# A change to a kernel

A Trainium2 kernel in Tile for eight cores. Each change is traced through the code before it is run; then its result is given, and at the end why.

## The inputs

From the reference program:

~~~python
kernel_name = 'mk_sandwich_d2_jaxref_r4_d745db'
~~~

The reference program's inputs, by name, type and shape, before any split over the cores:

~~~text
L0_attn_x: bfloat16 [4, 1024, 256]
L0_attn_wq: bfloat16 [256, 256]
L0_attn_bq: bfloat16 [256]
L0_attn_wk: bfloat16 [256, 256]
L0_attn_bk: bfloat16 [256]
L0_attn_wv: bfloat16 [256, 256]
L0_attn_bv: bfloat16 [256]
L0_attn_wo: bfloat16 [256, 256]
L0_attn_bo: bfloat16 [256]
L0_ffn_sg_w: bfloat16 [512, 256]
L0_ffn_su_w: bfloat16 [512, 256]
L0_ffn_sd_w: bfloat16 [256, 512]
L0_ffn_router_w: bfloat16 [8, 256]
L0_ffn_routing_bias: bfloat16 [8]
L0_ffn_wg: bfloat16 [8, 512, 256]
L0_ffn_wu: bfloat16 [8, 512, 256]
L0_ffn_wd: bfloat16 [8, 256, 512]
L1_attn_Wq: bfloat16 [256, 256]
L1_attn_bq: bfloat16 [256]
L1_attn_Wk: bfloat16 [256, 64]
L1_attn_bk: bfloat16 [64]
L1_attn_Wv: bfloat16 [256, 64]
L1_attn_bv: bfloat16 [64]
L1_attn_Wo: bfloat16 [256, 256]
L1_attn_bo: bfloat16 [256]
L1_ffn_gate_w: bfloat16 [8, 256]
L1_ffn_W1: bfloat16 [8, 384, 256]
L1_ffn_W2: bfloat16 [8, 256, 192]
L1_ffn_Ws1: bfloat16 [768, 256]
L1_ffn_Ws2: bfloat16 [256, 384]
~~~

## The kernel

This version passes the check below.

~~~python
import concourse.bass as bass
import concourse.tile as tile
from concourse import mybir
from concourse.masks import make_identity
BF = mybir.dt.bfloat16
F32 = mybir.dt.float32
ALU = mybir.AluOpType
ACT = mybir.ActivationFunctionType
AX = mybir.AxisListType
RG = [list(range(8))]
SHIFT = 160.0
def input_shard_spec():
    r8 = ("core_a", "core_b", "hbm")
    r4 = ("core_a", "core_b")
    return {
        "L0_attn_x": (None, r8, None),
        "L0_ffn_wg": (r8, None, None),
        "L0_ffn_wu": (r8, None, None),
        "L0_ffn_wd": (r8, None, None),
        "L0_ffn_sg_w": (r4, "hbm"),
        "L0_ffn_su_w": (r4, "hbm"),
        "L0_ffn_sd_w": ("hbm", r4),
        "L1_ffn_W1": (r8, None, None),
        "L1_ffn_W2": (r8, None, None),
    }
def kernel(tc, ins, outs):
    nc = tc.nc
    out = outs[0]
    with tc.sbuf_pool(name="cst", bufs=1) as cst, tc.sbuf_pool(name="wk", bufs=2) as wk, tc.sbuf_pool(
        name="wk3", bufs=3
    ) as wk3, tc.sbuf_pool(name="wk8", bufs=7) as wk8, tc.psum_pool(name="psc", bufs=1) as psc, tc.psum_pool(name="pgen", bufs=2) as pgen, tc.psum_pool(
        name="pacc", bufs=1
    ) as pacc, tc.psum_pool(name="pav", bufs=1) as pav:
        def ct(shape, dt, name):
            return cst.tile(shape, dt, name=name)
        with tc.manual_schedule():
            emit(tc, nc, ins, out, cst, wk, wk3, wk8, psc, pgen, pacc, pav)
def emit(tc, nc, ins, out, cst, wk, wk3, wk8, psc, pgen, pacc, pav):
    def ct(shape, dt, name):
        return cst.tile(shape, dt, name=name)
    kp = "(k p) n -> p k n"
    DMA = nc.sync.dma_start
    x0 = ct([128, 4, 256], BF, "x0")
    wkv = ct([128, 2, 512], BF, "wkv")
    bkvr = ct([1, 512], BF, "bkvr")
    bqr = ct([1, 256], BF, "bqr")
    bor = ct([1, 256], BF, "bor")
    wq0 = ct([128, 2, 256], BF, "wq0")
    wo0 = ct([128, 2, 256], BF, "wo0")
    for b in range(4):
        (nc.sync if b % 2 == 0 else nc.scalar).dma_start(out=x0[:, b, :], in_=ins["L0_attn_x"][b, :, :])
    nc.scalar.dma_start(out=wkv[:, :, 0:256], in_=ins["L0_attn_wk"][:, :].rearrange(kp, p=128))
    DMA(out=wkv[:, :, 256:512], in_=ins["L0_attn_wv"][:, :].rearrange(kp, p=128))
    row = "(o n) -> o n"
    DMA(out=bkvr[:, 0:256], in_=ins["L0_attn_bk"][:].rearrange(row, o=1))
    DMA(out=bkvr[:, 256:512], in_=ins["L0_attn_bv"][:].rearrange(row, o=1))
    DMA(out=wq0[:], in_=ins["L0_attn_wq"][:, :].rearrange(kp, p=128))
    DMA(out=bqr[:], in_=ins["L0_attn_bq"][:].rearrange(row, o=1))
    sgu = ct([128, 3, 128], BF, "sgu")
    wg = ct([128, 4, 256], BF, "wg")
    wu = ct([128, 4, 256], BF, "wu")
    wd = ct([128, 2, 512], BF, "wd")
    DMA(out=sgu[:, 0, :], in_=ins["L0_ffn_sg_w"][:, :])
    DMA(out=sgu[:, 1, :], in_=ins["L0_ffn_su_w"][:, :])
    DMA(out=sgu[:, 2, :], in_=ins["L0_ffn_sd_w"][:, :])
    DMA(out=wg[:], in_=ins["L0_ffn_wg"][0, :, :].rearrange(kp, p=128))
    DMA(out=wu[:], in_=ins["L0_ffn_wu"][0, :, :].rearrange(kp, p=128))
    DMA(out=wd[:], in_=ins["L0_ffn_wd"][0, :, :].rearrange(kp, p=128))
    DMA(out=wo0[:], in_=ins["L0_attn_wo"][:, :].rearrange(kp, p=128))
    DMA(out=bor[:], in_=ins["L0_attn_bo"][:].rearrange(row, o=1))
    rw = ct([8, 256], BF, "rw")
    rb = ct([128, 8], BF, "rb")
    gw = ct([8, 256], BF, "gw")
    DMA(out=rw[:], in_=ins["L0_ffn_router_w"][:, :])
    DMA(out=rb[:], in_=ins["L0_ffn_routing_bias"][:].partition_broadcast(128))
    DMA(out=gw[:], in_=ins["L1_ffn_gate_w"][:, :])
    wq1r = ct([128, 2, 256], BF, "wq1r")
    wk1r = ct([128, 2, 64], BF, "wk1r")
    wv1 = ct([128, 2, 64], BF, "wv1")
    wo1 = ct([128, 2, 256], BF, "wo1")
    bo1 = ct([128, 256], BF, "bo1")
    bv1 = ct([128, 64], BF, "bv1")
    brq = ct([4, 4, 32], BF, "brq")
    brk = ct([1, 4, 32], BF, "brk")
    def loads1():
        DMA(out=wq1r[:], in_=ins["L1_attn_Wq"][:, :].rearrange(kp, p=128))
        DMA(out=wk1r[:], in_=ins["L1_attn_Wk"][:, :].rearrange(kp, p=128))
        DMA(out=wv1[:], in_=ins["L1_attn_Wv"][:, :].rearrange(kp, p=128))
        DMA(out=brq[:, :, 0:16], in_=ins["L1_attn_bq"][:].rearrange("(h g d) -> g h d", h=4, g=4))
        DMA(out=brk[0:1, :, 0:16], in_=ins["L1_attn_bk"][:].rearrange("(o h d) -> o h d", o=1, h=4))
        DMA(out=wo1[:], in_=ins["L1_attn_Wo"][:, :].rearrange(kp, p=128))
        DMA(out=bo1[:], in_=ins["L1_attn_bo"][:].partition_broadcast(128))
        DMA(out=bv1[:], in_=ins["L1_attn_bv"][:].partition_broadcast(128))
    nhalf = ct([128, 1], F32, "nhalf")
    nc.gpsimd.memset(nhalf[:], -0.5)
    ident = ct([128, 128], BF, "ident")
    make_identity(nc, ident[:])
    ones = ct([1, 512], BF, "ones")
    nc.vector.memset(ones[:], 1.0)
    identf = ct([128, 128], F32, "identf")
    nc.vector.tensor_copy(identf[:], ident[:])
    mask = ct([128, 8], F32, "mask")
    with nc.allow_low_precision("0/1 mask"):
        nc.vector.reduce_sum(mask[:], ident[:].rearrange("p (h e) -> p h e", e=16), axis=AX.X)
    nc.vector.memset(brq[:], 0.0)
    nc.vector.memset(brk[:], 0.0)
    nc.vector.memset(brq[:, :, 16:17], -SHIFT)
    nc.vector.memset(brk[:, :, 16:17], 1.0)
    loads1()
    wo0f = ct([128, 2, 256], F32, "wo0f")
    wq1 = ct([128, 2, 4, 4, 32], BF, "wq1")
    wk1 = ct([128, 2, 4, 32], BF, "wk1")
    def gen(dt=F32, n=512):
        return pgen.tile([128, n], dt, name="gen")
    big = psc.tile([128, 4, 512], F32, name="sc")
    def hop(n):
        for _ in range(n):
            yield
    def transp(dst, src, np_=128):
        nc.tensor.transpose(dst, src, ident[0:np_, 0:np_])
    def copy(act, o, s):
        if act:
            nc.scalar.copy(o, s)
        else:
            nc.vector.tensor_copy(o, s)
    def stats(src):
        st = wk8.tile([128, 6], F32, name="st")
        mv = wk8.tile([128, 2], F32, name="mv")
        ve = wk8.tile([128, 1], F32, name="ve")
        rs = wk8.tile([128, 1], F32, name="rs")
        nc.vector.bn_stats(st[:], src)
        nc.vector.bn_aggr(mv[:], st[:])
        nc.gpsimd.tensor_scalar(ve[:], mv[:, 1:2], 1e-5, 1.0, ALU.add, ALU.mult)
        nc.gpsimd.tensor_tensor(rs[:], ve[:], nhalf[:], ALU.pow)
        return mv, rs
    def ln_tile(dst, src, mv, rs):
        nc.vector.tensor_scalar(dst, src, mv[:, 0:1], rs[:], ALU.subtract, ALU.mult)
    def drain(g):
        for _ in g:
            pass
    def seq(*gs):
        for g in gs:
            yield from g
    def par(main, *sides):
        acc = [0.0] * len(sides)
        live = [True] * len(sides)
        for _ in main:
            for k, (g, rate) in enumerate(sides):
                acc[k] += rate
                while live[k] and acc[k] >= 1:
                    acc[k] -= 1
                    live[k] = next(g, "end") != "end"
            yield
        gs = [g for (g, _), l in zip(sides, live) if l]
        while gs:
            gs = [g for g in gs if next(g, "end") != "end"]
            yield
    warm = gen()
    for k in range(30):
        nc.tensor.matmul(warm[:, 0:128], ident[:], ident[:], start=True, stop=True)
    xT0 = ct([128, 2, 512], BF, "xT0")
    kvc = ct([128, 4, 2, 17], F32, "kvc")
    qT0 = ct([128, 2, 512], F32, "qT0")
    ln0 = [stats(x0[:, b, :]) for b in range(4)]
    def l0_in(b):
        xn = wk3.tile([128, 256], BF, name="xn")
        ln_tile(xn[:], x0[:, b, :], *ln0[b])
        tp = gen(BF, 1024)
        for kk in range(2):
            transp(tp[:, kk * 128 : kk * 128 + 128], xn[:, kk * 128 : kk * 128 + 128])
        copy(
            b % 2,
            xT0[:, :, b * 128 : b * 128 + 128],
            tp[:, 0:256].rearrange("p (k t) -> p k t", k=2),
        )
    def l0_kv(p):
        for i in range(2):
            b = 2 * p + i
            for kk in range(2):
                nc.tensor.matmul(
                    big[:, b, :], xT0[:, kk, b * 128 : b * 128 + 128], wkv[:, kk, :], start=kk == 0, stop=False
                )
            nc.tensor.matmul(big[:, b, :], ones[:, 0:128], bkvr[:], start=False, stop=True)
        bs = slice(2 * p, 2 * p + 2)
        kf = wk.tile([128, 2, 256], BF, name="kf")
        vf = wk.tile([128, 2, 2, 129], BF, name="vf")
        mn = wk.tile([128, 2, 256], F32, name="wb")
        ex = wk.tile([128, 2, 256], F32, name="wb1")
        nc.gpsimd.memset(vf[:, :, :, 128:129], 1.0)
        nc.scalar.activation(mn[:], big[:, bs, 0:256], ACT.Relu, scale=-1.0)
        nc.scalar.activation(ex[:], mn[:], ACT.Exp, scale=-1.0)
        nc.scalar.copy(vf[:, :, :, 0:128], big[:, bs, 256:512].rearrange("p b (j n) -> p b j n", j=2))
        nc.vector.scalar_tensor_tensor(kf[:], big[:, bs, 0:256], 0.0, ex[:], ALU.max, ALU.add)
        return kf, vf
    def l0_state(b, kf, vf):
        ps = gen()
        for j in range(2):
            nc.tensor.matmul(
                ps[:, j * 129 : j * 129 + 129],
                kf[:, b % 2, j * 128 : j * 128 + 128],
                vf[:, b % 2, j, :],
                start=j == 0,
                stop=True,
                skip_group_check=True,
            )
        tm = wk.tile([128, 2, 8, 16], F32, name="tm")
        p3 = ps[:, 0:258].rearrange("p (j n) -> p j n", j=2)
        nc.vector.tensor_tensor(
            tm[:],
            p3[:, :, 0:128].rearrange("p j (h e) -> p j h e", e=16),
            mask[:].unsqueeze(1).unsqueeze(3).to_broadcast([128, 2, 8, 16]),
            ALU.mult,
        )
        nc.vector.reduce_sum(kvc[:, b, :, 0:16], tm[:].rearrange("p j h e -> p j e h"), axis=AX.X)
        nc.vector.tensor_copy(kvc[:, b, :, 16], p3[:, :, 128])
    mysh = ct([128, 384], BF, "mysh")
    evsh = ct([128, 8, 384], BF, "evsh")
    myw = [ct([128, 768], BF, "myw%d" % i) for i in range(4)]
    evw = [ct([128, 8, 768], BF, "evw%d" % i) for i in range(4)]
    myl = ct([128, 1280], BF, "myl")
    def w0_share():
        ps = pacc.tile([128, 1024], BF, name="acc")
        for k, a in enumerate((0, 2, 1)):
            transp(ps[:, k * 128 : k * 128 + 128], sgu[:, a, :])
        nc.scalar.copy(mysh[:, 0:256], ps[:, 0:256])
        nc.scalar.mul(mysh[:, 256:384], ps[:, 256:384], 0.5)
    def w0_expert(i):
        ps = (pav if i % 2 == 0 else pacc).tile([128, 1024], BF, name="av" if i % 2 == 0 else "acc")
        for kk in range(2):
            ks = slice(kk * 128, kk * 128 + 128)
            transp(ps[:, kk * 128 : kk * 128 + 128], wg[:, i, ks])
            transp(ps[:, 256 + kk * 128 : 384 + kk * 128], wu[:, i, ks])
            transp(ps[:, 512 + kk * 128 : 640 + kk * 128], wd[:, kk, i * 128 : i * 128 + 128])
        copy(i % 2 == 0, myw[i][:], ps[:, 0:768])
    def l0_q(j):
        ps = gen()
        js = slice(j * 128, j * 128 + 128)
        for kk in range(2):
            nc.tensor.matmul(ps[:], wq0[:, kk, js], xT0[:, kk, :], start=kk == 0, stop=False)
        nc.tensor.matmul(ps[:], bqr[:, js], ones[:], start=False, stop=True)
        mq = wk.tile([128, 512], F32, name="wb")
        eq = wk.tile([128, 512], F32, name="wb1")
        nc.scalar.activation(mq[:], ps[:], ACT.Relu, scale=-1.0)
        nc.scalar.activation(eq[:], mq[:], ACT.Exp, scale=-1.0)
        nc.vector.scalar_tensor_tensor(qT0[:, j, :], ps[:], 0.0, eq[:], ALU.max, ALU.add)
    l0_in(0)
    l0_in(1)
    l0_in(2)
    l0_in(3)
    kv0 = l0_kv(0)
    kv1 = l0_kv(1)
    w0_share()
    l0_state(0, *kv0)
    l0_state(1, *kv0)
    w0_expert(0)
    l0_state(2, *kv1)
    l0_state(3, *kv1)
    kva = ct([128, 8, 136], F32, "evl")
    with tc.collective(replica_groups=RG, shared_outs=[kva[:]], sems=1) as cc:
        (rsem,) = cc.sems
        inc = cc.remote_dma_broadcast_einops(
            kva[:], kvc[:].rearrange("p b j e -> p (b j e)"), remote_sem=rsem, repeat="R p f -> S p R f"
        )
        cc.wait_inc(rsem, inc, acquire=[kva[:]])
    def gather(dst, src):
        with tc.collective(replica_groups=RG, shared_outs=[dst[:]], sems=1) as cc:
            (rsem,) = cc.sems
            inc = cc.remote_dma_broadcast_einops(dst[:], src[:], remote_sem=rsem, repeat="R p f -> S p R f")
            cc.wait_inc(rsem, inc, acquire=[dst[:]])
    l0_q(0)
    w0_expert(1)
    l0_q(1)
    w0_expert(2)
    w0_expert(3)
    with tc.collective(
        replica_groups=RG, shared_outs=[evsh[:]] + [e[:] for e in evw], sems=5
    ) as cc:
        incs = []
        for k, (d, s) in enumerate([(evsh, mysh)] + list(zip(evw, myw))):
            incs.append(
                cc.remote_dma_broadcast_einops(
                    d[:], s[:], remote_sem=cc.sems[k], repeat="R p f -> S p R f"
                )
            )
        for k, d in enumerate([evsh] + evw):
            cc.wait_inc(cc.sems[k], incs[k], acquire=[d[:]])
    rwT = ct([128, 2, 8], F32, "rwT")
    gwT = ct([128, 2, 8], F32, "gwT")
    ps = gen(BF, 1024)
    for kk in range(2):
        ks = slice(kk * 128, kk * 128 + 128)
        transp(ps[:, kk * 8 : kk * 8 + 8], rw[:, ks], 8)
        transp(ps[:, 16 + kk * 8 : 24 + kk * 8], gw[:, ks], 8)
    nc.scalar.copy(rwT[:].rearrange("p k e -> p (k e)"), ps[:, 0:16])
    nc.scalar.copy(gwT[:].rearrange("p k e -> p (k e)"), ps[:, 16:32])
    nc.scalar.copy(wo0f[:], wo0[:])
    xr = ct([128, 4, 256], F32, "xr")
    xT = ct([128, 2, 512], BF, "xT")
    def chain(b, src, xin, rT, lg_of, act, lag):
        mv1, rs1 = stats(src)
        yield from hop(lag)
        t = wk.tile([128, 256], F32, name="ct")
        nmr = wk.tile([128, 1], F32, name="nmr")
        nc.vector.scalar_tensor_tensor(t[:], src, rs1[:], xin, ALU.mult, ALU.add)
        nc.vector.scalar_tensor_tensor(nmr[:], mv1[:, 0:1], -1.0, rs1[:], ALU.mult, ALU.mult)
        mv2, rs2 = stats(t[:])
        nc.gpsimd.tensor_scalar(xr[:, b, :], t[:], 1.0, nmr[:], ALU.mult, ALU.add)
        yield from hop(lag)
        bt = slice(b * 128, b * 128 + 128)
        if rT is None:
            xf = wk.tile([128, 256], BF, name="xfb")
            ln_tile(xf[:], t[:], mv2, rs2)
            yield from hop(lag)
            ps = gen(BF, 1024)
            for kk in range(2):
                transp(ps[:, kk * 128 : kk * 128 + 128], xf[:, kk * 128 : kk * 128 + 128])
            copy(act, xT[:, :, bt], ps[:, 0:256].rearrange("p (k t) -> p k t", k=2))
            yield from hop(lag)
            return
        xf = wk.tile([128, 256], F32, name="xf")
        ln_tile(xf[:], t[:], mv2, rs2)
        yield from hop(lag)
        ps = gen()
        for kk in range(2):
            nc.tensor.transpose(ps[:, kk * 128 : kk * 128 + 128], xf[:, kk * 128 : kk * 128 + 128], identf[:])
        xTf = wk.tile([128, 2, 128], F32, name="tm")
        nc.vector.tensor_copy(xTf[:], ps[:, 0:256].rearrange("p (k t) -> p k t", k=2))
        nc.gpsimd.tensor_copy(xT[:, :, bt], xTf[:])
        yield from hop(lag)
        ps = gen()
        for kk in range(2):
            nc.tensor.matmul(ps[:, 0:8], xTf[:, kk, :], rT[:, kk, :], start=kk == 0, stop=kk == 1)
        yield from lg_of(b, ps[:, 0:8])
    xw, wbs = {}, {}
    wts0 = [ct([128, 8], BF, "wts%d" % b) for b in range(4)]
    def bcast_w(dst, lhs, act):
        n = len(lhs)
        for q in range(0, n, 4):
            m = min(4, n - q)
            ps = gen()
            for k in range(m):
                nc.tensor.matmul(
                    ps[:, k * 128 : k * 128 + 128], lhs[q + k], ident[:], start=k == 0, stop=True, skip_group_check=True
                )
            copy(act, dst[:, q : q + m, :].rearrange("p e t -> p (e t)"), ps[:, 0 : m * 128])
            yield
    def small(n, dt=F32):
        return wk.tile([128, 8], dt, name=n)
    def route0(act, lag=1):
        def f(b, lp):
            lg, th, pr, pm, m8 = small("lg"), small("th8"), small("pr"), small("pm"), small("m8")
            sm = wk.tile([128, 1], F32, name="sm")
            wts = wts0[b]
            nc.vector.tensor_tensor(lg[:], lp, rb[:], ALU.add)
            nc.scalar.activation(th[:], lg[:], ACT.Tanh, scale=0.5)
            nc.vector.max(m8[:], lg[:])
            yield from hop(lag)
            nc.vector.tensor_scalar(pr[:], th[:], 1.0, None, ALU.add)
            nc.vector.scalar_tensor_tensor(pm[:], lg[:], m8[:, 1:2], pr[:], ALU.is_ge, ALU.mult)
            nc.vector.reduce_sum(sm[:], pm[:], axis=AX.X)
            nc.vector.reciprocal(sm[:], sm[:])
            nc.vector.tensor_scalar(wts[:], pm[:], sm[:], 0.5, ALU.mult, ALU.mult)
            yield
        return f
    def scale_x(b, act):
        wb = wk.tile([128, 8, 128], BF, name="wb")
        yield from bcast_w(wb, [wts0[b][:, e : e + 1].to_broadcast([128, 128]) for e in range(8)], act)
        xw[b] = wk.tile([128, 8, 2, 128], BF, name="xw")
        for e in range(8):
            nc.gpsimd.tensor_tensor(
                xw[b][:, e, :, :],
                xT[:, :, b * 128 : b * 128 + 128],
                wb[:, e : e + 1, :].to_broadcast([128, 2, 128]),
                ALU.mult,
            )
            if e % 2:
                yield
    def route1(act, lag):
        def f(b, lp):
            lg, pr, pm, m8, nm = small("lg"), small("pr"), small("pm"), small("m8"), small("th8")
            sm = wk.tile([128, 1], F32, name="sm")
            wts = small("wts", BF)
            nc.vector.tensor_copy(lg[:], lp)
            nc.vector.max(m8[:], lg[:])
            nc.vector.tensor_scalar(nm[:], lg[:], m8[:, 0:1], None, ALU.subtract)
            nc.scalar.activation(pr[:], nm[:], ACT.Exp)
            yield from hop(lag)
            nc.vector.reduce_sum(sm[:], pr[:], axis=AX.X)
            nc.vector.scalar_tensor_tensor(pm[:], lg[:], m8[:, 1:2], pr[:], ALU.is_ge, ALU.mult)
            nc.vector.reciprocal(sm[:], sm[:])
            nc.vector.tensor_scalar(wts[:], pm[:], sm[:], 0.5, ALU.mult, ALU.mult)
            wr = wk.tile([128, 8, 64], BF, name="wr")
            nc.gpsimd.tensor_copy(wr[:], wts[:].unsqueeze(2).to_broadcast([128, 8, 64]))
            yield from hop(lag)
            lhs = []
            for p in range(4):
                for k in range(2):
                    lhs.append(wts[:, 2 * p + k : 2 * p + k + 1].to_broadcast([128, 128]))
                lhs.append(wr[:, 2 * p : 2 * p + 2, :].rearrange("p a c -> p (a c)"))
            wbs[b] = wk.tile([128, 12, 128], BF, name="wb1")
            yield from bcast_w(wbs[b], lhs, act)
        return f
    def ffn(units, silu, tiles, acc):
        n = len(units)
        hs = {}
        def gu(t):
            gl, ul, sc, _ = units[t]
            w = len(gl) * 128
            ps = tiles(t)
            first = True
            for side, lst in ((0, gl), (1, ul)):
                for s, (l0, l1, r0, r1) in enumerate(lst):
                    o = ps[:, side * w + s * 128 : side * w + s * 128 + 128]
                    nc.tensor.matmul(o, l0, r0, start=first, stop=False, skip_group_check=True)
                    nc.tensor.matmul(o, l1, r1, start=False, stop=True, skip_group_check=True)
                    first = False
            aa = wk3.tile([128, 256], BF, name="aa")
            hh = wk8.tile([128, 256], BF, name="hh")
            if silu:
                nc.scalar.activation(aa[:, 0:w], ps[:, 0:w], ACT.Silu)
            else:
                th = wk3.tile([128, 256], BF, name="th")
                nc.scalar.activation(th[:, 0:w], ps[:, 0:w], ACT.Tanh, scale=0.5)
                nc.vector.scalar_tensor_tensor(aa[:, 0:w], th[:, 0:w], 1.0, ps[:, 0:w], ALU.add, ALU.mult)
            if sc is not None:
                nc.gpsimd.tensor_tensor(aa[:, 0:w], aa[:, 0:w], sc, ALU.mult)
            if silu:
                nc.vector.scalar_tensor_tensor(hh[:, 0:w], aa[:, 0:w], 2.0, ps[:, w : 2 * w], ALU.mult, ALU.mult)
            else:
                nc.vector.tensor_tensor(hh[:, 0:w], aa[:, 0:w], ps[:, w : 2 * w], ALU.mult)
            hs[t] = hh
        def down(t):
            ds = units[t][3]
            hh = hs.pop(t)
            for s, d in enumerate(ds):
                nc.tensor.matmul(
                    acc[:],
                    hh[:, s * 128 : s * 128 + 128],
                    d,
                    start=(t == 0 and s == 0),
                    stop=(t == n - 1 and s == len(ds) - 1),
                    skip_group_check=True,
                )
        done = 0
        for t in range(n):
            gu(t)
            if t >= min(5, n - 2):
                for _ in range(2):
                    if done < t - 1:
                        down(done)
                        done += 1
            yield
        while done < n:
            down(done)
            done += 1
            yield
    def gen_tiles(t):
        return gen()
    def mix_tiles(t):
        return big[:, t // 2 % 4, :] if t % 2 else gen()
    accs = {}
    def ffn0(b, silu, tiles):
        bt = slice(b * 128, b * 128 + 128)
        x0r = (xT[:, 0, bt], xT[:, 1, bt])
        units = []
        for ip in range(2):
            g, u, d = [], [], []
            for i in (2 * ip, 2 * ip + 1):
                g.append((evsh[:, 2 * i, 0:128], evsh[:, 2 * i + 1, 0:128]) + x0r)
                u.append((evsh[:, 2 * i, 256:384], evsh[:, 2 * i + 1, 256:384]) + x0r)
                d.append(evsh[:, 2 * i : 2 * i + 2, 128:256])
            units.append((g, u, None, d))
        for ip in range(2):
            for e in range(8):
                xe = (xw[b][:, e, 0, :], xw[b][:, e, 1, :])
                g, u, d = [], [], []
                for i in (2 * ip, 2 * ip + 1):
                    W = evw[i]
                    g.append((W[:, e, 0:128], W[:, e, 128:256]) + x0r)
                    u.append((W[:, e, 256:384], W[:, e, 384:512]) + xe)
                    d.append(W[:, e, 512:768])
                units.append((g, u, None, d))
        accs[b] = pacc.tile([128, 256], F32, name="acc")
        yield from ffn(units, silu, tiles, accs[b])
    KV = ct([128, 8, 136], F32, "KV")
    def l0_out(b, act):
        kvs = wk.tile([128, 2, 17], F32, name="kvs")
        nc.vector.reduce_sum(
            kvs[:].rearrange("p j e -> p (j e)"),
            kva[:, :, b * 34 : b * 34 + 34].rearrange("p r f -> p f r"),
            axis=AX.X,
        )
        for j in range(2):
            nc.vector.tensor_tensor(
                KV[:, 2 * b + j, 0:128].rearrange("p (h e) -> p h e", e=16),
                mask[:].unsqueeze(2).to_broadcast([128, 8, 16]),
                kvs[:, j, 0:16].unsqueeze(1).to_broadcast([128, 8, 16]),
                ALU.mult,
            )
        nc.vector.tensor_tensor(
            KV[:, 2 * b : 2 * b + 2, 128:136],
            mask[:].unsqueeze(1).to_broadcast([128, 2, 8]),
            kvs[:, :, 16].unsqueeze(2).to_broadcast([128, 2, 8]),
            ALU.mult,
        )
        yield
        ps = big[:, b, :]
        for j in range(2):
            nc.tensor.matmul(
                ps[:, j * 136 : j * 136 + 136],
                qT0[:, j, b * 128 : b * 128 + 128],
                KV[:, b * 2 + j, :],
                start=j == 0,
                stop=True,
                skip_group_check=True,
            )
        yield
        zz = wk.tile([128, 2, 8], F32, name="zz")
        z = wk.tile([128, 2, 8], F32, name="z")
        pv = ps[:, 0:272].rearrange("p (j f) -> p j f", j=2)
        nc.vector.tensor_scalar(zz[:], pv[:, :, 128:136], 1e-6, None, ALU.add)
        nc.vector.reciprocal(z[:], zz[:])
        att = wk.tile([128, 256], F32, name="mn")
        nc.vector.tensor_tensor(
            att[:].rearrange("p (j h e) -> p j h e", j=2, e=16),
            pv[:, :, 0:128].rearrange("p j (h e) -> p j h e", e=16),
            z[:].unsqueeze(3).to_broadcast([128, 2, 8, 16]),
            ALU.mult,
        )
        yield
        tp = gen()
        for j in range(2):
            nc.tensor.transpose(tp[:, j * 128 : j * 128 + 128], att[:, j * 128 : j * 128 + 128], identf[:])
        aT = wk.tile([128, 256], F32, name="ex")
        copy(act, aT[:], tp[:, 0:256])
        yield
        for j in range(2):
            nc.tensor.matmul(ps[:, 0:256], aT[:, j * 128 : j * 128 + 128], wo0f[:, j, :], start=j == 0, stop=False)
        nc.tensor.matmul(ps[:, 0:256], ones[:, 0:128], bor[:], start=False, stop=True)
        yield
        yield from chain(b, ps[:, 0:256], x0[:, b, :], rwT, route0(act), act, 1)
    bq1T = ct([128, 4], F32, "bq1T")
    bk1T = ct([128, 1], F32, "bk1T")
    s4 = ct([128, 4, 256], F32, "s4")
    kve, q1 = {}, {}
    def att_setup():
        nc.gpsimd.memset(wq1[:], 0.0)
        nc.gpsimd.memset(wk1[:], 0.0)
        for kk in range(2):
            nc.gpsimd.tensor_copy(
                wq1[:, kk, :, :, 0:16], wq1r[:, kk, :].rearrange("p (h g d) -> p g h d", h=4, g=4)
            )
            nc.gpsimd.tensor_copy(wk1[:, kk, :, 0:16], wk1r[:, kk, :].rearrange("p (h d) -> p h d", h=4))
        ps = gen(BF, 1024)
        transp(ps[:, 0:4], brq[:].rearrange("g h d -> g (h d)"), 4)
        transp(ps[:, 4:5], brk[:].rearrange("g h d -> g (h d)"), 1)
        nc.vector.tensor_copy(bq1T[:], ps[:, 0:4])
        nc.vector.tensor_copy(bk1T[:], ps[:, 4:5])
        yield
    def att_pre(b, lag):
        bt = slice(b * 128, b * 128 + 128)
        kvm = wk.tile([128, 196], BF, name="kvm")
        kve[b] = wk.tile([128, 8, 196], BF, name="kve")
        q1[b] = wk.tile([128, 4, 128], BF, name="q1")
        nc.gpsimd.memset(kvm[:, 128:196], 1.0)
        ps = gen()
        for kk in range(2):
            nc.tensor.matmul(
                ps[:, 0:128], wk1[:, kk, :, :].rearrange("p h d -> p (h d)"), xT[:, kk, bt], start=kk == 0, stop=kk == 1, skip_group_check=True
            )
        for kk in range(2):
            nc.tensor.matmul(ps[:, 128:192], xT[:, kk, bt], wv1[:, kk, :], start=False, stop=kk == 1, skip_group_check=True)
        nc.vector.tensor_scalar(kvm[:, 0:128], ps[:, 0:128], bk1T[:, 0:1], None, ALU.add)
        nc.vector.tensor_tensor(
            kvm[:, 128:196].rearrange("p (h e) -> p h e", e=17)[:, :, 0:16],
            ps[:, 128:192].rearrange("p (h d) -> p h d", d=16),
            bv1[:].rearrange("p (h d) -> p h d", d=16),
            ALU.add,
        )
        gather(kve[b], kvm)
        yield
        ps = gen()
        for g in range(4):
            for kk in range(2):
                nc.tensor.matmul(
                    ps[:, g * 128 : g * 128 + 128],
                    wq1[:, kk, g, :, :].rearrange("p h d -> p (h d)"),
                    xT[:, kk, bt],
                    start=(g == 0 and kk == 0),
                    stop=kk == 1,
                    skip_group_check=True,
                )
        nc.vector.tensor_tensor(
            q1[b][:],
            ps[:].rearrange("p (g t) -> p g t", g=4),
            bq1T[:].unsqueeze(2).to_broadcast([128, 4, 128]),
            ALU.add,
        )
        yield
    avs, ats = {}, {}
    def att(b):
        av = avs[b] = pav.tile([128, 512], F32, name="av")
        ees = {}
        def score(t):
            c, hp = t // 2, t % 2
            ps = big[:, :, hp * 256 : hp * 256 + 256]
            for h in range(4):
                hs = slice(32 * h, 32 * h + 32)
                nc.tensor.matmul(
                    ps[:, h, :],
                    kve[b][hs, c, 0:128],
                    q1[b][hs, 2 * hp : 2 * hp + 2, :].rearrange("p g t -> p (g t)"),
                    start=True,
                    stop=True,
                    skip_group_check=True,
                )
            ees[t] = wk3.tile([128, 4, 2, 128], BF, name="ee")
            nc.scalar.activation(ees[t][:].rearrange("p h g t -> p h (g t)"), ps, ACT.Exp, scale=0.25)
        def value(t):
            c, hp = t // 2, t % 2
            ee = ees.pop(t)
            for h in range(4):
                for gi in range(2):
                    o = ((2 * hp + gi) * 4 + h) * 17
                    nc.tensor.matmul(
                        av[:, o : o + 17],
                        ee[:, h, gi, :],
                        kve[b][:, c, 128 + 17 * h : 145 + 17 * h],
                        start=(t == 0 and h == 0 and gi == 0),
                        stop=(c == 7),
                        skip_group_check=True,
                    )
        score(0)
        for t in range(16):
            if t < 15:
                score(t + 1)
            if t:
                value(t - 1)
            yield
        value(15)
        av = avs[b]
        a3 = av[:, 0:272].rearrange("p (n e) -> p n e", e=17)
        rc = wk.tile([128, 16], F32, name="rc")
        nc.vector.reciprocal(rc[:], a3[:, :, 16])
        at = ats[b] = wk.tile([128, 256], BF, name="att")
        nc.vector.tensor_tensor(
            at[:].rearrange("p (n e) -> p n e", e=16),
            a3[:, :, 0:16],
            rc[:].unsqueeze(2).to_broadcast([128, 16, 16]),
            ALU.mult,
        )
    def att_post(b, act, lag):
        yield from hop(lag)
        at = ats[b]
        tp = gen(BF, 1024)
        for j in range(2):
            transp(tp[:, j * 128 : j * 128 + 128], at[:, j * 128 : j * 128 + 128])
        aT = wk.tile([128, 256], BF, name="aT")
        copy(act, aT[:], tp[:, 0:256])
        yield from hop(lag)
        po = gen()
        for j in range(2):
            nc.tensor.matmul(po[:, 0:256], aT[:, j * 128 : j * 128 + 128], wo1[:, j, :], start=j == 0, stop=j == 1)
        nc.vector.tensor_tensor(s4[:, b, :], po[:, 0:256], bo1[:], ALU.add)
        yield
        yield from chain(b, s4[:, b, :], xr[:, b, :], gwT, route1(act, lag), act, lag)
    evl = ct([128, 8, 1280], BF, "evl")
    w1 = ct([128, 3, 256], BF, "wg")
    w2 = ct([128, 2, 256], BF, "wu")
    ws1 = ct([128, 6, 256], BF, "ws1")
    ws2 = ct([128, 2, 384], BF, "wd")
    s1T = ct([128, 2, 768], BF, "s1T")
    s2T = ct([128, 3, 256], BF, "s2T")
    w2t = ct([128, 4, 256], BF, "w2t")
    tails = ct([128, 2, 2, 8, 64], BF, "tails")
    def l1_loads():
        DMA(out=w1[:], in_=ins["L1_ffn_W1"][0, :, :].rearrange(kp, p=128))
        w2src = ins["L1_ffn_W2"][0, :, :].rearrange(kp, p=128)
        DMA(out=w2[:, :, 0:192], in_=w2src)
        DMA(out=w2[:, :, 192:256], in_=w2src[:, :, 128:192])
        DMA(out=ws1[:], in_=ins["L1_ffn_Ws1"][:, :].rearrange(kp, p=128))
        DMA(out=ws2[:], in_=ins["L1_ffn_Ws2"][:, :].rearrange(kp, p=128))
    def l1_weights():
        ps = gen(BF, 1024)
        for kk in range(2):
            ks = slice(kk * 128, kk * 128 + 128)
            o = kk * 128
            transp(ps[:, o : o + 128], w1[:, 0, ks])
            tb = 512 + kk * 128
            transp(ps[:, tb : tb + 128], w1[:, 1, ks])
            transp(ps[:, 256 + o : 384 + o], w1[:, 2, ks])
        nc.scalar.copy(myl[:, 0:256], ps[:, 0:256])
        yt = ps[:, 512:768].rearrange("p (k c) -> p k c", k=2)
        y2 = ps[:, 256:512].rearrange("p (k c) -> p k c", k=2)
        d0 = myl[:, 256:512].rearrange("p (k c) -> p k c", k=2)
        nc.scalar.copy(myl[:, 512:640].rearrange("p (k c) -> p k c", k=2), yt[:, :, 0:64])
        nc.scalar.copy(d0[:, :, 0:64], yt[:, :, 64:128])
        nc.scalar.copy(d0[:, :, 64:128], y2[:, :, 0:64])
        nc.scalar.copy(myl[:, 640:768].rearrange("p (k c) -> p k c", k=2), y2[:, :, 64:128])
        yield
        ps = gen(BF, 1024)
        for hh in range(2):
            transp(ps[:, hh * 128 : hh * 128 + 128], w2[:, hh, 0:128])
            transp(ps[:, 256 + hh * 128 : 384 + hh * 128], w2[:, hh, 128:256])
        nc.scalar.copy(myl[:, 768:1280], ps[:, 0:512])
        gather(evl, myl)
        yield
        for kk in range(2):
            ks = slice(kk * 128, kk * 128 + 128)
            ps = gen(BF, 1024)
            for m in range(6):
                transp(ps[:, m * 128 : m * 128 + 128], ws1[:, m, ks])
            nc.scalar.mul(s1T[:, kk, 0:384], ps[:, 0:384], 0.5)
            nc.scalar.copy(s1T[:, kk, 384:768], ps[:, 384:768])
            yield
        ps = gen(BF, 1024)
        for hh in range(2):
            for m in range(3):
                transp(ps[:, m * 256 + hh * 128 : m * 256 + hh * 128 + 128], ws2[:, hh, m * 128 : m * 128 + 128])
        nc.scalar.copy(s2T[:].rearrange("p m d -> p (m d)"), ps[:, 0:768])
        yield
    def l1_tails():
        for p in range(4):
            nc.gpsimd.tensor_copy(w2t[0:64, p, :], evl[0:64, 2 * p, 1024:1280])
            nc.gpsimd.tensor_copy(w2t[64:128, p, :], evl[64:128, 2 * p + 1, 1024:1280])
            nc.gpsimd.tensor_copy(tails[:, p // 2, p % 2, :, :], evl[:, :, 512 + p * 64 : 576 + p * 64])
            yield
    def ffn1(b, silu, tiles):
        bt = slice(b * 128, b * 128 + 128)
        xr0 = (xT[:, 0, bt], xT[:, 1, bt])
        wb = wbs[b]
        subs = []
        for m in range(3):
            ms = slice(m * 128, m * 128 + 128)
            gs = slice(384 + m * 128, 512 + m * 128)
            subs.append(((s1T[:, 0, gs], s1T[:, 1, gs]) + xr0, (s1T[:, 0, ms], s1T[:, 1, ms]) + xr0, s2T[:, m, :]))
        for p in range(4):
            for t in range(2):
                e = 2 * p + t
                subs.append(
                    (
                        (evl[:, e, 256:384], evl[:, e, 384:512]) + xr0,
                        (evl[:, e, 0:128], evl[:, e, 128:256]) + xr0,
                        evl[:, e, 768:1024],
                    )
                )
            pr = slice(2 * p, 2 * p + 2)
            subs.append(
                (
                    tuple(tails[:, 1, kk, pr, :].rearrange("p a c -> p (a c)") for kk in range(2)) + xr0,
                    tuple(tails[:, 0, kk, pr, :].rearrange("p a c -> p (a c)") for kk in range(2)) + xr0,
                    w2t[:, p, :],
                )
            )
        parts = [(0, 2), (2, 3)] + [(k, k + 2) for k in range(3, 15, 2)]
        units = []
        for a, z in parts:
            sc = None if a < 3 else wb[:, a - 3 : z - 3, :].rearrange("p a t -> p (a t)")
            s = subs[a:z]
            units.append(([k[0] for k in s], [k[1] for k in s], sc, [k[2] for k in s]))
        accs[b] = pacc.tile([128, 256], F32, name="acc")
        yield from ffn(units, silu, tiles, accs[b])
    def out_post(b):
        acc = accs[b]
        mv, rs = stats(acc[:])
        yield
        ys = wk.tile([128, 256], F32, name="ct")
        ob = wk.tile([128, 256], BF, name="ob")
        oall = ct([128, 8, 256], BF, "KV")
        ln_tile(ys[:], acc[:], mv, rs)
        nc.vector.tensor_tensor(ob[:], ys[:], xr[:, b, :], ALU.add)
        gather(oall, ob)
        yield
        DMA(out=out[b, :, :].rearrange("(r p) f -> p r f", p=128), in_=oall[:])
    def post0(b, act, lag):
        yield from hop(lag - 1)
        yield from chain(b, accs[b][:], xr[:, b, :], None, None, act, lag)
        yield from att_pre(b, lag)
    l1_loads()
    drain(par(l0_out(0, True), (l0_out(1, True), 1)))
    drain(scale_x(0, True))
    drain(
        par(
            ffn0(0, True, gen_tiles),
            (seq(par(l0_out(2, True), (l0_out(3, True), 1)), att_setup(), scale_x(1, True)), 1),
        )
    )
    drain(par(ffn0(1, True, mix_tiles), (post0(0, True, 1), 1), (scale_x(2, True), 0.5), (l1_weights(), 0.4)))
    drain(
        par(
            att(0),
            (ffn0(2, False, gen_tiles), 1.2),
            (post0(1, False, 2), 1),
            (scale_x(3, False), 0.5),
            (l1_tails(), 0.25),
        )
    )
    drain(par(att(1), (ffn0(3, False, gen_tiles), 1.2), (post0(2, False, 2), 1), (att_post(0, False, 2), 1.3)))
    drain(
        par(
            att(2),
            (post0(3, False, 2), 1),
            (att_post(1, False, 2), 1.3),
            (seq(ffn1(0, False, gen_tiles), out_post(0)), 0.7),
        )
    )
    drain(par(att(3), (att_post(2, False, 2), 1.3), (seq(ffn1(1, False, gen_tiles), out_post(1)), 0.7)))
    drain(par(att_post(3, True, 1), (ffn1(2, False, gen_tiles), 0.7)))
    drain(par(ffn1(3, True, mix_tiles), (out_post(2), 0.5)))
    drain(out_post(3))
~~~

## The check

Each version is built for the chip and then run in the instruction-level simulator with its race detector on. The run must end, and the outputs must be finite and agree with the reference within bounds. A version can fail by a data race, a semaphore race, a deadlock, NaN or inf, wrong values, a read of memory that it has not written, or a refusal by the build. The simulator fills memory that was never written with NaN and refuses most reads of bytes that still belong to an earlier tile. Tile gives a tile its slot at its first write; tiles of one tag take their slots in the order in which the code first writes them, while other ready work may be reordered; a deadlock over slots is found when the kernel is built.

## Change 1, to the kernel above

~~~diff
--- before.py
+++ after.py
@@ -4,6 +4,7 @@
 from concourse.masks import make_identity
 BF = mybir.dt.bfloat16
 F32 = mybir.dt.float32
+FR = mybir.dt.float32r
 ALU = mybir.AluOpType
 ACT = mybir.ActivationFunctionType
 AX = mybir.AxisListType
@@ -107,7 +108,7 @@
     nc.vector.memset(brq[:, :, 16:17], -SHIFT)
     nc.vector.memset(brk[:, :, 16:17], 1.0)
     loads1()
-    wo0f = ct([128, 2, 256], F32, "wo0f")
+    wo0f = ct([128, 2, 256], FR, "wo0f")
     wq1 = ct([128, 2, 4, 4, 32], BF, "wq1")
     wk1 = ct([128, 2, 4, 32], BF, "wk1")
     def gen(dt=F32, n=512):
@@ -160,7 +161,7 @@
         nc.tensor.matmul(warm[:, 0:128], ident[:], ident[:], start=True, stop=True)
     xT0 = ct([128, 2, 512], BF, "xT0")
     kvc = ct([128, 4, 2, 17], F32, "kvc")
-    qT0 = ct([128, 2, 512], F32, "qT0")
+    qT0 = ct([128, 2, 512], FR, "qT0")
     ln0 = [stats(x0[:, b, :]) for b in range(4)]
     def l0_in(b):
         xn = wk3.tile([128, 256], BF, name="xn")
@@ -482,7 +483,7 @@
                 units.append((g, u, None, d))
         accs[b] = pacc.tile([128, 256], F32, name="acc")
         yield from ffn(units, silu, tiles, accs[b])
-    KV = ct([128, 8, 136], F32, "KV")
+    KV = ct([128, 8, 136], FR, "KV")
     def l0_out(b, act):
         kvs = wk.tile([128, 2, 17], F32, name="kvs")
         nc.vector.reduce_sum(
@@ -531,7 +532,7 @@
         tp = gen()
         for j in range(2):
             nc.tensor.transpose(tp[:, j * 128 : j * 128 + 128], att[:, j * 128 : j * 128 + 128], identf[:])
-        aT = wk.tile([128, 256], F32, name="ex")
+        aT = wk.tile([128, 256], FR, name="ex")
         copy(act, aT[:], tp[:, 0:256])
         yield
         for j in range(2):
@@ -598,11 +599,28 @@
         )
         yield
     avs, ats = {}, {}
-    def att(b):
+    def att(b, quad):
         av = avs[b] = pav.tile([128, 512], F32, name="av")
         ees = {}
         def score(t):
             c, hp = t // 2, t % 2
+            if not quad:
+                ps = big[:, 2 * hp : 2 * hp + 2, :]
+                for i in range(2):
+                    h = hp * 2 + i
+                    hs = slice(32 * h, 32 * h + 32)
+                    nc.tensor.matmul(
+                        ps[:, i, :],
+                        kve[b][hs, c, 0:128],
+                        q1[b][hs, :, :].rearrange("p g t -> p (g t)"),
+                        start=True,
+                        stop=True,
+                    )
+                ees[t] = wk3.tile([128, 2, 4, 128], BF, name="ee")
+                nc.scalar.activation(
+                    ees[t][:].rearrange("p s g t -> p (s g t)"), ps.rearrange("p s n -> p (s n)"), ACT.Exp, scale=0.25
+                )
+                return
             ps = big[:, :, hp * 256 : hp * 256 + 256]
             for h in range(4):
                 hs = slice(32 * h, 32 * h + 32)
@@ -619,17 +637,17 @@
         def value(t):
             c, hp = t // 2, t % 2
             ee = ees.pop(t)
-            for h in range(4):
-                for gi in range(2):
-                    o = ((2 * hp + gi) * 4 + h) * 17
-                    nc.tensor.matmul(
-                        av[:, o : o + 17],
-                        ee[:, h, gi, :],
-                        kve[b][:, c, 128 + 17 * h : 145 + 17 * h],
-                        start=(t == 0 and h == 0 and gi == 0),
-                        stop=(c == 7),
-                        skip_group_check=True,
-                    )
+            for i in range(8):
+                h, g = (i // 2, 2 * hp + i % 2) if quad else (2 * hp + i // 4, i % 4)
+                o = (g * 4 + h) * 17
+                nc.tensor.matmul(
+                    av[:, o : o + 17],
+                    ee[:, i // 2, i % 2, :] if quad else ee[:, i // 4, i % 4, :],
+                    kve[b][:, c, 128 + 17 * h : 145 + 17 * h],
+                    start=(t == 0 and i == 0),
+                    stop=(c == 7),
+                    skip_group_check=True,
+                )
         score(0)
         for t in range(16):
             if t < 15:
@@ -777,34 +795,37 @@
         yield from chain(b, accs[b][:], xr[:, b, :], None, None, act, lag)
         yield from att_pre(b, lag)
     l1_loads()
-    drain(par(l0_out(0, True), (l0_out(1, True), 1)))
-    drain(scale_x(0, True))
     drain(
         par(
-            ffn0(0, True, gen_tiles),
-            (seq(par(l0_out(2, True), (l0_out(3, True), 1)), att_setup(), scale_x(1, True)), 1),
+            l0_out(0, True),
+            (l0_out(1, True), 1),
+            (l0_out(2, True), 1),
+            (l0_out(3, True), 1),
+            (seq(att_setup(), l1_weights()), 0.5),
         )
     )
-    drain(par(ffn0(1, True, mix_tiles), (post0(0, True, 1), 1), (scale_x(2, True), 0.5), (l1_weights(), 0.4)))
+    drain(scale_x(0, True))
+    drain(par(ffn0(0, True, mix_tiles), (scale_x(1, True), 0.4)))
+    drain(par(ffn0(1, True, mix_tiles), (post0(0, True, 2), 1), (scale_x(2, True), 0.4)))
     drain(
         par(
-            att(0),
+            att(0, True),
             (ffn0(2, False, gen_tiles), 1.2),
             (post0(1, False, 2), 1),
             (scale_x(3, False), 0.5),
             (l1_tails(), 0.25),
         )
     )
-    drain(par(att(1), (ffn0(3, False, gen_tiles), 1.2), (post0(2, False, 2), 1), (att_post(0, False, 2), 1.3)))
+    drain(par(att(1, True), (ffn0(3, False, gen_tiles), 1.2), (post0(2, False, 2), 1), (att_post(0, False, 2), 1.3)))
     drain(
         par(
-            att(2),
+            att(2, False),
             (post0(3, False, 2), 1),
             (att_post(1, False, 2), 1.3),
             (seq(ffn1(0, False, gen_tiles), out_post(0)), 0.7),
         )
     )
-    drain(par(att(3), (att_post(2, False, 2), 1.3), (seq(ffn1(1, False, gen_tiles), out_post(1)), 0.7)))
+    drain(par(att(3, False), (att_post(2, False, 2), 1.3), (seq(ffn1(1, False, gen_tiles), out_post(1)), 0.7)))
     drain(par(att_post(3, True, 1), (ffn1(2, False, gen_tiles), 0.7)))
     drain(par(ffn1(3, True, mix_tiles), (out_post(2), 0.5)))
     drain(out_post(3))
~~~

### Trace

**Step 1. The hunks in order.**
- `FR = mybir.dt.float32r` is added.
- `wo0f`, `qT0`, `KV` and `aT` (wk tag "ex") become FR, with the same 4 bytes per element.
- `att(b, quad)`: with `quad` False, `score` writes `big[:, 2*hp:2*hp+2, :]`, two heads with N=512 each. The "ee" tile becomes [128,2,4,128].
- `value` becomes one loop over i, indexed by `quad`.
- Schedule: all four `l0_out` run in one `par`, beside `seq(att_setup(), l1_weights())` at 0.5.
- `ffn0(0)` now uses `mix_tiles` beside `scale_x(1)`, `post0(0)` gets lag 2, and `l1_weights` leaves the `ffn0(1)` phase.
- The `att` calls gain True, True, False, False.

**Step 2. FR operands.** Are both operands of each matmul of one type? `qT0[:, j, ...]` with `KV[:, b*2+j, :]` is FR with FR; `aT` with `wo0f` is FR with FR. The bias matmul `ones` with `bor` stays BF with BF and only adds into the same fp32 PSUM. The producers write FR directly: DVE `scalar_tensor_tensor` for `qT0`, DVE `tensor_tensor` for `KV`, `copy(act, aT[:], ...)`, and `nc.scalar.copy(wo0f[:], wo0[:])`. The `kvs` sum stays F32. No DMA touches these tiles, so the DMA cast rule does not arise. `oall` under tag "KV" needs 8·256·2 = 4096 bytes against 8·136·4 = 4352. The Trainium skill lists no rule that these shapes break.

**Step 3. `score` and `value` without quad.** Take t=0: c=0, hp=0, heads 0 and 1 go to banks 0 and 1 of `big`. At t=1: hp=1, heads 2 and 3 go to banks 2 and 3. At t=15: c=7, hp=1. Each matmul writes 512 fp32, one whole bank, and the two row tiles never share a bank, which is the case the PSUM page warns about. The exp reads 2·512 = 1024 values per partition into 2·4·128 elements of "ee". In `value`, i=5 at hp=1 gives h=3, g=1, o=(4+3)·17=119, and operand `ee[:, 1, 1, :]`, which is head 3, group 1. With quad, i=5 gives h=2, g=2hp+1 and `ee[:, 2, 1, :]`, as before. The start flag stays at t=0, i=0. The indices agree.

**Step 4. `l1_weights` earlier.** `evl` has the tag of `kva` ("evl", bufs=1). Its side gets a step on every second main step: step 2 runs `att_setup`, step 4 the first part, step 6 reaches `gather(evl, myl)`. All `kva` reads are in segment 1 of the four `l0_out`, at step 1. Those reads come first, so the slot can be released before the gather.

**Step 5. The four chains in `par`.** Each main step runs one segment of `l0_out(0)`, then `next` once on 1, 2 and 3 (rate 1). The code order is therefore S1(0..3), S2(0..3), and so on. The segments: S1 `kvs`/`KV`; S2 matmul into `big[:, b, :]`; S3 `att` ("mn"); S4 `tp = gen()` and `aT`; S5 output matmul; S6 first stats; S7 `t` ("ct"); S8 `xf`; S9 transposes into `gen()`, then `xTf` ("tm"); S10 `ps = gen()` reading `xTf`, then the start of `route0`; S11 the rest. Pool wk has 2 slots per tag, and pgen has 2 slots for "gen".

**Step 6. "mn", "ex", "ct", "xf".** Does a third tile of these tags stick?
- `mn` of chain 2 waits for S4(0), a PE transpose into a "gen" that is first in that row. It can go ahead.
- `ex` of chain 2 waits for S5(0), which writes `big` and needs no pool slot.
- `ct` of chain 2 waits for the DVE `ln_tile` of S8(0), later in code on the same engine. This blocks only if DVE keeps the printed order; what `tc.manual_schedule()` permits is not printed. With reordering, S8(0) has its inputs and a free "xf" slot.
- `xf` of chain 2 waits for S9(0), whose "gen" precedes S9(2)'s.

The "mv" and "rs" tags have 7 slots; the eighth waits only on S7(0). Only "ct" depends on the order policy.

**Step 7. "tm" against "gen".** In S9: `nc.tensor.transpose(ps[...], xf[...], identf[:])`, then `nc.vector.tensor_copy(xTf[:], ps[:, 0:256]...)`. In S10: `ps = gen()` and `nc.tensor.matmul(ps[:, 0:8], xTf[:, kk, :], rT[:, kk, :], ...)`.

The trips by hand:
- S9(0): gen A is filled, tm0 is written, A is freed.
- S9(1): gen B is filled, tm1 is written, B is freed.
- S9(2): a gen slot is filled; `xTf` needs a third "tm". tm0 is freed only when the matmul of S10(0) has read it.
- S9(3): the other gen slot is filled; its `xTf` needs tm1, freed only by S10(1).

S10(0) must first-write its own "gen" tile, which follows those of S9(2) and S9(3) in code. Both slots are held by these two, each until its copy into "tm" has run. So S10(0) waits for a gen slot, the slots wait for the tm2 and tm3 copies, and those wait for S10(0) and S10(1).

**Step 8. Can reordering break the cycle?** S10(0)'s gen cannot be written ahead of S9(2)'s, since tiles of one tag are first written in code order. The gens of `l1_weights` take the same slots and release none held by S9(2) or S9(3). The earlier pairing had only two chains in step, hence two `xTf` and no third. The cycle closes under either order policy.

**Step 9. Remaining places.** `ffn0(0)` with `mix_tiles` uses `big` after all four outputs have been read. `scale_x(1)` and `scale_x(2)` keep two "xw" live. These raise nothing ahead of step 7.

**Step 10. Weighing.** The "tm"/"gen" cycle is certain on every permitted order and would be met while slots are assigned during the build. The "ct" wait is a possible second instance of the same failure, and the FR operands leave a small chance of a refusal. The forecast is a deadlock.

Verdict before the run: it deadlocks (chance of passing: 5 in 100).

### Result

The version deadlocked.

~~~text
concourse.bass_interp.DeadlockException: Deadlock detected!
Tile ex_535 (needed by I-536, InstTensorCopy from kernel.py::124) is waiting for a slot of tag 'ex' (without tag= or offset=, a tile's tag is its name) of pool 'wk' (bufs=2); all of that tag's slots are held by ex_525, ex_530.
Tile gen_542 (needed by I-543, InstMatmult from kernel.py::121) is waiting for a slot of tag 'gen' (without tag= or offset=, a tile's tag is its name) of pool 'pgen' (bufs=2); all of that tag's slots are held by gen_532, gen_537.
If the tiles on a line above must be live at the same time, raise bufs= for their tag or give some of them another tag.
Core 0, ins I-541, InstTensorCopy from kernel.py::124 deadlocked waiting for instruction I-536, InstTensorCopy from kernel.py::124 to start in instruction I-541
Core 0, ins I-544, InstMatmult from kernel.py::121 deadlocked waiting for instruction I-543, InstMatmult from kernel.py::121 to start in instruction I-544
Core 0, ins I-545, InstMatmult from kernel.py::121 deadlocked waiting for instruction I-544, InstMatmult from kernel.py::121 to start in instruction I-545
Core 0, ins I-547, InstMatmult from kernel.py::121 deadlocked waiting for instruction I-544, InstMatmult from kernels/tile
~~~

## Trying a fix

The cut message names ex_535 (I-536, chain 2's `aT` copy) behind ex_525 and ex_530, and gen_542 (I-543) behind gen_532 and gen_537. Line 121 is likely `transp` in `l1_weights`, entered at step 4 after four S4 segments. Its gen waits for chain 2's copy, which needs S5(0) to free ex_525. S5(0) stands behind I-543 on TensorE, where I-544 waits for I-543. Step 6 missed this. The four-wide `par` with that 0.5 side sets it off; "ct" and "tm" would stick likewise. A repair must keep two chains live. Pairing within one `par` costs no slots, unlike more buffers, but moves the last `kva` reads to step 12, so the `evl` gather must not stay at step 6.

~~~diff
--- before.py
+++ after.py
@@ -798,9 +798,7 @@
     drain(
         par(
-            l0_out(0, True),
-            (l0_out(1, True), 1),
-            (l0_out(2, True), 1),
-            (l0_out(3, True), 1),
-            (seq(att_setup(), l1_weights()), 0.5),
+            seq(l0_out(0, True), l0_out(2, True)),
+            (seq(l0_out(1, True), l0_out(3, True)), 1),
+            (seq(att_setup(), l1_weights()), 0.25),
         )
     )
~~~

Two chains hold at most two "ex", "ct", "xf" and "tm" tiles, and every "gen" is copied out in its own segment, so slot waits point backwards. Each chain yields 11 times; S1(2) and S1(3) fall in step 12. At rate 0.25 the third side call also falls in step 12, after them, so `evl` follows the last `kva` read. No space is added. Hidden risks are FR rounding that flips a routing choice, and the new `att` form; both look smaller than the cure. Chance of passing: 77 in 100.

The patched version passed the check.

The run confirms that pairing the chains and moving the side to 0.25 passes the check; not run on a chip. It cures the fault but adds more order than needed: chains 2 and 3 wait for all of 0 and 1, giving up the four-wide overlap. "A repair must keep two chains live" is false: four may overlap if each slot's freeing read comes early enough in code order. Neither line was tested alone.

## Why change 1 failed

The rule, from the message: Tile's build stops when slots and engine order form a circle, and here each engine keeps code order. A wait for a slot is therefore safe only if, for at least one of the tag's held slots, no read that frees it stands, on its own engine, behind an instruction that waits, directly or through another tag or engine, for a slot of that tag. Before the change the chains ran in pairs, so no third "ex" came before the output matmuls on the first two.

On a chip. The build stops while the instructions are being ordered, so no program exists and nothing reaches a chip.

The trace in hindsight. The outcome was forecast by a wrong cause: steps 7 and 8 rested on "tm"/"gen", while the message names "ex"/"gen". By the code the "tm" circle exists too, but lies behind the reported one (not run).

Step 6 is false for "ex". It let the third tile pass because S5(0) "writes `big` and needs no pool slot", and overlooked that S5(0) queues behind an instruction that needs a "gen". "Only "ct" depends on the order policy" is false too: "ex" does, and so does "lg", whose third tile is written on DVE in S10(2) ahead of the S11(0) read that frees a slot (not run).

Step 10 is false in saying that the "tm" cycle "would be met" during the build: the build stops at "ex" first. In code order the "ct" wait, called only "a possible second instance", also comes before "tm".

The message settles the order open in step 6: within an engine, instructions wait for the one before to start, so "ct" would also block (not run). In the patched version "ct" and "tm" have no third tile before chain 0 has ended. Step 5 holds for the four-wide schedule.

To carry over. When more generators are interleaved than a tag has slots, write out each engine's code order, including the side generators, and ask whether the reader that frees a slot stands behind an instruction that waits, directly or through another full tag, for that slot.
